# A change to a kernel

A Trainium2 kernel in Tile for eight cores. Each change is traced through the code before it is run; then its result is given, and at the end why.

## The inputs

From the reference program:

~~~python
kernel_name = 'mk_conv_seq_d1_conv_nhwc64_3acdc1'
_drawn_inputs = setup_float32
def setup_float32(seed: int = 0):
    np.random.seed(seed)
    _w = jnp.asarray
    def _rec_inputs():
        import jax
        import jax.numpy as jnp
        _gk = jax.random.key(0)
        x = -0.000125 + 0.9999 * jax.random.normal(jax.random.fold_in(_gk, 1), (8, 128, 512, 64), jnp.float32)
        return x
    x = _rec_inputs()
    def _L0_conv_setup():
        import jax, jax.numpy as jnp
        import numpy as np
        B, C, N, T = (8, 128, 512, 64)
        key = jax.random.key(0)
        ks = jax.random.split(key, 16)
        s = 0.05
        return {'x': jax.random.normal(ks[0], (B, C, N, T), jnp.float32), 'W_w': jax.random.normal(ks[1], (C, C), jnp.float32) * s, 'W_b': jax.random.normal(ks[2], (C,), jnp.float32) * s, 'conv_w': jax.random.normal(ks[3], (C, C), jnp.float32) * s, 'conv_b': jax.random.normal(ks[4], (C,), jnp.float32) * s, 'theta': jax.random.normal(ks[5], (C, C), jnp.float32) * s, 'memory': jax.random.normal(ks[6], (N, C), jnp.float32) * s, 'a_vec': jax.random.uniform(ks[7], (2 * C, 1), jnp.float32) * s, 'cw': jax.random.normal(ks[8], (N, N), jnp.float32) * s, 'cwa': jax.random.normal(ks[9], (N, N), jnp.float32) * s, 'fc_w': jax.random.normal(ks[10], (1, 2), jnp.float32) * s, 'fc_b': jax.random.normal(ks[11], (1,), jnp.float32) * s, 'emb': jax.random.normal(ks[12], (1, C, N, 1), jnp.float32), 'cheb': jax.random.normal(ks[13], (1, N, N), jnp.float32)}
    _L0_conv_all = _L0_conv_setup()
    _L0_conv_in = {k: v for k, v in _L0_conv_all.items() if k in ('W_w', 'W_b', 'conv_w', 'conv_b', 'theta', 'memory', 'a_vec', 'cw', 'cwa', 'fc_w', 'fc_b', 'emb', 'cheb', )}
    del _L0_conv_all
    return {
        "x": x,
        "L0_conv_W_w": _L0_conv_in["W_w"],
        "L0_conv_W_b": _L0_conv_in["W_b"],
        "L0_conv_conv_w": _L0_conv_in["conv_w"],
        "L0_conv_conv_b": _L0_conv_in["conv_b"],
        "L0_conv_theta": _L0_conv_in["theta"],
        "L0_conv_memory": _L0_conv_in["memory"],
        "L0_conv_a_vec": _L0_conv_in["a_vec"],
        "L0_conv_cw": _L0_conv_in["cw"],
        "L0_conv_cwa": _L0_conv_in["cwa"],
        "L0_conv_fc_w": _L0_conv_in["fc_w"],
        "L0_conv_fc_b": _L0_conv_in["fc_b"],
        "L0_conv_emb": _L0_conv_in["emb"],
        "L0_conv_cheb": _L0_conv_in["cheb"],
    }
def setup_float32(seed=0):
    import zlib
    import numpy as np
    out = dict(_drawn_inputs(seed))
    spreads = {}
    factors = {'L0_conv_W_w': 7.439,
     'L0_conv_W_b': 4.09,
     'L0_conv_conv_w': 3.678,
     'L0_conv_theta': 3.4,
     'L0_conv_memory': 200.0,
     'L0_conv_a_vec': 8.0,
     'L0_conv_cw': 8.0,
     'L0_conv_cwa': 200.0,
     'L0_conv_fc_w': 200.0,
     'L0_conv_conv_b': 8.0}
    for name, (base, spread) in spreads.items():
        noise = np.random.default_rng([zlib.crc32(name.encode()), seed]).standard_normal(out[name].shape)
        drawn = base * np.exp(spread * noise) if base else spread * noise
        out[name] = jnp.asarray(drawn.astype(out[name].dtype))
    for name, factor in factors.items():
        out[name] = (out[name] * factor).astype(out[name].dtype)
    return out
def setup_inputs():
    return {k: jnp.asarray(v).astype(jnp.bfloat16) for k, v in setup_float32(0).items()}
~~~

## The kernel

This version passes the check below.

~~~python
from concourse import mybir, bass, masks
from concourse.libnrt import get_dma_mask_from_physical, logical_to_physical_core_id
BF = mybir.dt.bfloat16
F32 = mybir.dt.float32
I32 = mybir.dt.int32
ALU = mybir.AluOpType
ACT = mybir.ActivationFunctionType
AX = mybir.AxisListType
C, N, T = 128, 512, 64
SCALE = 1.0 / (128.0 ** 0.5)
NDROP = N - int(N * 0.8)
MC = 128
SC = 32
TQ = 16
NB = 4
STEPS = N // SC
NS0, NS1 = 6, 2
RS, NST = 5, 3
NL = 12
ALAG, KLAG = 2, 2
NEG = -3.0e38
W = 8
DAMP = (1.0, 1.0, 0.8, 0.6)
def input_shard_spec():
    quarter = ("core_b", "hbm")
    return {
        "x": ("core_a", None, None, quarter),
        "L0_conv_cw": (quarter, None),
        "L0_conv_cwa": (quarter, None),
    }
def kernel(tc, ins, outs):
    nc = tc.nc
    x, out = ins["x"], outs[0]
    SP, POOL, DVE = mybir.EngineType.SP, mybir.EngineType.Pool, mybir.EngineType.DVE
    from contextlib import ExitStack
    with ExitStack() as es:
        big = es.enter_context(tc.sbuf_pool(name="big", bufs=1))
        cst = es.enter_context(tc.sbuf_pool(name="cst", bufs=1))
        wk = es.enter_context(tc.sbuf_pool(name="wk", bufs=1))
        sm = es.enter_context(tc.sbuf_pool(name="sm", bufs=2))
        rxp = es.enter_context(tc.sbuf_pool(name="rx", bufs=1))
        psb = es.enter_context(tc.psum_pool(name="psb", bufs=2))
        pss = es.enter_context(tc.psum_pool(name="pss", bufs=4))
        es.enter_context(tc.manual_schedule())
        xs = [big.tile([128, N, TQ], BF, name=f"x{k}") for k in range(NB)]
        rx = [rxp.tile([128, SC * T], BF, name=f"r{i}") for i in range(RS)]
        pieces = [rxp.tile([128, 3, SC * TQ], BF, name=f"pc{i}") for i in range(NS0)]
        staging = [rxp.tile([128, SC, T], BF, name=f"st{i}") for i in range(NST)]
        hpr = [rxp.tile([128, 3, N], F32, name=f"hpr{i}") for i in range(2)]
        adjs = [rxp.tile([128, 4, N], BF, name=f"adj{i}") for i in range(2)]
        hps = [rxp.tile([128, N], F32, name=f"hp{i}") for i in range(2)]
        wraw = {k: cst.tile([128, 128], BF, name="raw" + k) for k in ("W_w", "theta", "conv_w")}
        vec = cst.tile([128, 4], BF, name="vec")
        memr = cst.tile([128, 4, 128], BF, name="memr")
        fcr = cst.tile([128, 3], BF, name="fcr")
        cwn = cst.tile([128, N], BF, name="cwn")
        cwan = cst.tile([128, N], BF, name="cwan")
        embt = cst.tile([128, N], BF, name="embt")
        nc.scalar.dma_start(out=wraw["W_w"][:], in_=ins["L0_conv_W_w"][:, :])
        for j in range(4):
            nc.sync.dma_start(out=xs[0][:, j * 128:(j + 1) * 128, :], in_=x[0][:, j * 128:(j + 1) * 128, :])
        nc.scalar.dma_start(out=vec[:, 0:1], in_=ins["L0_conv_W_b"].rearrange("(p o) -> p o", o=1))
        nc.scalar.dma_start(out=vec[:, 1:2], in_=ins["L0_conv_a_vec"][0:128, :])
        nc.scalar.dma_start(out=vec[:, 2:3], in_=ins["L0_conv_a_vec"][128:256, :])
        nc.scalar.dma_start(out=vec[:, 3:4], in_=ins["L0_conv_conv_b"].rearrange("(p o) -> p o", o=1))
        for k in ("theta", "conv_w"):
            nc.sync.dma_start(out=wraw[k][:], in_=ins["L0_conv_" + k][:, :])
        nc.sync.dma_start(out=memr[:], in_=ins["L0_conv_memory"].rearrange("(a p) c -> p a c", p=128))
        nc.scalar.dma_start(out=fcr[:, 0:2], in_=ins["L0_conv_fc_w"][:, :].broadcast_to([128, 2]))
        nc.scalar.dma_start(out=fcr[:, 2:3], in_=ins["L0_conv_fc_b"].rearrange("(p o) -> p o", o=1).broadcast_to([128, 1]))
        nc.sync.dma_start(out=cwn[:], in_=ins["L0_conv_cw"][:, :])
        nc.sync.dma_start(out=cwan[:], in_=ins["L0_conv_cwa"][:, :])
        nc.sync.dma_start(out=embt[:], in_=ins["L0_conv_emb"][0, :, :, 0])
        ident = cst.tile([128, 128], BF, name="ident")
        masks.make_identity(nc, ident[:])
        def transpose_to(dst, src):
            pt = pss.tile([128, 128], BF, name="ps")
            nc.tensor.transpose(pt[:], src, ident[:])
            nc.vector.tensor_copy(dst, pt[:])
        def hpart(k):
            ph = pss.tile([128, N], F32, name="ps")
            for i in range(4):
                for t in range(TQ):
                    nc.tensor.matmul(ph[:, i * 128:(i + 1) * 128], WwT[:], xs[k][:, i * 128:(i + 1) * 128, t], start=(i == 0 and t == 0), stop=(t == TQ - 1), skip_group_check=True)
            nc.scalar.copy(hps[k % 2][:], ph[:])
        warm = pss.tile([128, 128], F32, name="ps")
        for _ in range(36):
            nc.tensor.matmul(warm[:], ident[:], ident[:], start=True, stop=True)
        WwT = cst.tile([128, 128], BF, name="WwT")
        thT = cst.tile([128, 128], BF, name="thT")
        cvT = cst.tile([128, 128], BF, name="cvT")
        transpose_to(WwT[:], wraw["W_w"][:])
        hpart(0)
        vf = cst.tile([128, 4], F32, name="vf")
        nc.vector.tensor_copy(vf[:], vec[:])
        wb64 = cst.tile([128, 1], F32, name="wb64")
        nc.vector.tensor_scalar_mul(wb64[:], vf[:, 0:1], float(T))
        a2b = cst.tile([128, 128], F32, name="a2b")
        nc.vector.memset(a2b[:], 1.0)
        nc.vector.tensor_scalar_mul(a2b[:], a2b[:], vf[:, 2:3])
        transpose_to(thT[:], wraw["theta"][:])
        transpose_to(cvT[:], wraw["conv_w"][:])
        memT = cst.tile([128, N], F32, name="memT")
        for i in range(4):
            transpose_to(memT[:, i * 128:(i + 1) * 128], memr[:, i, :])
        P2T = cst.tile([128, 128], BF, name="P2T")
        PT = cst.tile([128, 128], BF, name="PT")
        brow = cst.tile([1, 128], BF, name="brow")
        pa = pss.tile([128, 128], F32, name="ps")
        nc.tensor.matmul(pa[:], thT[:], cvT[:], start=True, stop=True)
        nc.vector.tensor_copy(P2T[:], pa[:])
        pb = pss.tile([128, 128], F32, name="ps")
        nc.tensor.matmul(pb[:], wraw["W_w"][:], P2T[:], start=True, stop=True)
        nc.vector.tensor_copy(PT[:], pb[:])
        pc = pss.tile([1, 128], F32, name="ps")
        nc.tensor.matmul(pc[:], vec[:, 0:1], P2T[:], start=True, stop=True)
        nc.vector.tensor_copy(brow[:], pc[:])
        fcf = cst.tile([128, 3], F32, name="fcf")
        nc.vector.tensor_copy(fcf[:], fcr[:])
        nc.vector.tensor_scalar_mul(cwn[:], cwn[:], -1.0)
        nc.vector.tensor_scalar_mul(cwan[:], cwan[:], -1.0)
        embx = cst.tile([128, N, 8], BF, name="embx")
        onesr = cst.tile([1, 128], BF, name="onesr")
        nc.vector.memset(onesr[:], 1.0)
        onec = cst.tile([128, 1], F32, name="onec")
        nc.vector.memset(onec[:], 1.0)
        newton = cst.tile([128, 1 + len(DAMP)], F32, name="newton")
        for n, v in enumerate((1.8 / N,) + tuple(7.4 / N / N * g for g in DAMP)):
            nc.vector.memset(newton[:, n:n + 1], v)
        iota = cst.tile([128, 2 * W], F32, name="iota")
        for n in range(2 * W):
            nc.gpsimd.memset(iota[:, n:n + 1], float(n))
        qv = (nc.vector.partition_id() % 4) * 128
        def mix(k, y, i):
            for q in range(TQ // 4):
                py = pss.tile([128, 4, 128], F32, name="ps")
                for j in range(4):
                    nc.tensor.matmul(py[:, j, :], xs[k][:, i * 128:(i + 1) * 128, q * 4 + j], PT[:], start=(j == 0), stop=False, skip_group_check=True)
                nc.tensor.matmul(py[:], onesr[:], brow[:, None, :].broadcast_to([1, 4, 128]), start=False, stop=True, skip_group_check=True)
                nc.scalar.copy(y[:, i, q * 4:(q + 1) * 4, :], py[:])
        def ytile():
            return wk.tile([128, 4, TQ, 128], BF, name="y", bufs=2)
        def adjacency(k):
            hr = hpr[k % 2]
            h = wk.tile([128, N], F32, name="h")
            nc.vector.scalar_tensor_tensor(h[:], hps[k % 2][:], wb64[:], hr[:, 0, :], ALU.add, ALU.add)
            nc.vector.tensor_add(h[:], h[:], hr[:, 1, :])
            nc.vector.tensor_add(h[:], h[:], hr[:, 2, :])
            hl = wk.tile([128, 128], F32, name="hl")
            nc.vector.tensor_copy(hl[:], h[:, bass.ds(qv, 128)])
            mx = sm.tile([128, 2], F32, name="mx")
            nm = sm.tile([128, 2], F32, name="nm")
            s = sm.tile([128, 2], F32, name="s")
            r = sm.tile([128, 2], F32, name="r")
            E = []
            for j, rhs in enumerate((memT, h)):
                l = pss.tile([128, N], F32, name="ps")
                nc.tensor.matmul(l[:], hl[:], rhs[:], start=True, stop=True)
                yield f"l{j}"
                Ej = wk.tile([128, N], F32, name=f"E{j}")
                nc.vector.tensor_scalar(Ej[:], l[:], 0.0, 0.0, ALU.max, ALU.max, accum_out=mx[:, j:j + 1])
                nc.vector.tensor_scalar_mul(nm[:, j:j + 1], mx[:, j:j + 1], -SCALE)
                nc.scalar.activation(Ej[:], Ej[:], ACT.Exp, bias=nm[:, j:j + 1], scale=SCALE, accum_out=s[:, j:j + 1])
                E.append(Ej)
                yield f"e{j}"
            pw1 = pss.tile([128, 1], F32, name="ps")
            nc.tensor.matmul(pw1[:], hl[:], vf[:, 1:2], start=True, stop=True)
            pw2 = pss.tile([128, N], F32, name="ps")
            nc.tensor.matmul(pw2[:], a2b[:], h[:], start=True, stop=True)
            wh1 = sm.tile([128, 1], F32, name="wh1")
            nc.vector.tensor_copy(wh1[:], pw1[:])
            nc.vector.reciprocal(r[:, 0:1], s[:, 0:1])
            aw = wk.tile([128, N], F32, name="aw")
            nc.vector.scalar_tensor_tensor(aw[:], pw2[:], wh1[:], cwn[:], ALU.add, ALU.mult)
            nc.vector.tensor_mul(r[:, 0:1], r[:, 0:1], fcf[:, 0:1])
            yield "aw"
            if k == 0:
                for kk in range(1, NB):
                    nc.scalar.dma_start(out=xs[kk][:], in_=x[kk])
            nc.vector.tensor_scalar(E[0][:], E[0][:], r[:, 0:1], fcf[:, 2:3], ALU.mult, ALU.add)
            nc.vector.reciprocal(r[:, 1:2], s[:, 1:2])
            nc.vector.tensor_mul(E[0][:], E[0][:], cwan[:])
            nc.vector.tensor_mul(r[:, 1:2], r[:, 1:2], fcf[:, 1:2])
            nc.vector.tensor_add(E[0][:], E[0][:], aw[:])
            nc.vector.scalar_tensor_tensor(E[1][:], E[1][:], r[:, 1:2], cwan[:], ALU.mult, ALU.mult)
            ng = aw
            mn = sm.tile([128, 1], F32, name="mn")
            nc.vector.tensor_tensor_reduce(ng[:], E[1][:], E[0][:], 1.0, 3.0e38, ALU.add, ALU.min, mn[:])
            S = sm.tile([128, 1], F32, name="S")
            rs = sm.tile([128, 1], F32, name="rs")
            Ef, cut = E
            nc.scalar.activation(Ef[:], ng[:], ACT.Exp, bias=mn[:], scale=-1.0, accum_out=S[:])
            yield "ng"
            sa = sm.tile([128, 1], F32, name="sa")
            steps_ = sm.tile([128, 1 + len(DAMP)], F32, name="nw")
            nc.vector.tensor_scalar(cut[:], ng[:], 0.0, 0.0, ALU.max, ALU.add, accum_out=sa[:])
            nc.vector.tensor_scalar_mul(steps_[:], newton[:], sa[:])
            t = steps_[:, 0:1]
            for n in range(len(DAMP)):
                d = sm.tile([128, 1], F32, name="d")
                nc.vector.tensor_scalar(cut[:], ng[:], t, -float(NDROP - W), ALU.is_gt, ALU.add, accum_out=d[:])
                tn = sm.tile([128, 1], F32, name="tn")
                nc.vector.scalar_tensor_tensor(tn[:], d[:], steps_[:, 1 + n:2 + n], t, ALU.mult, ALU.add)
                t = tn[:]
            left = sm.tile([128, 1], F32, name="left")
            nc.vector.tensor_scalar(cut[:], ng[:], t, float(NDROP), ALU.is_gt, ALU.subtract, accum_out=left[:])
            dev = sm.tile([128, 1], F32, name="dev")
            off = sm.tile([128, 1], F32, name="off")
            nc.vector.tensor_scalar(dev[:], left[:], -float(W), None, ALU.add)
            nc.vector.scalar_tensor_tensor(dev[:], dev[:], 1.0, dev[:], ALU.mult, ALU.mult)
            nc.vector.tensor_scalar(off[:], dev[:], float(W * W), None, ALU.is_gt)
            yield "off"
            poff = pss.tile([1, 1], F32, name="ps")
            nc.tensor.matmul(poff[:], off[:], onec[:], start=True, stop=True)
            never = sm.tile([128, 2 * W], F32, name="never")
            nc.vector.tensor_scalar(never[:], iota[:], left[:], 3.0e38, ALU.is_ge, ALU.mult)
            nc.vector.scalar_tensor_tensor(cut[:], cut[:], NEG, ng[:], ALU.mult, ALU.add)
            nc.vector.reciprocal(rs[:], S[:])
            nc.scalar.activation(Ef[:], Ef[:], ACT.Copy, scale=rs[:])
            noff = sm.tile([1, 1], I32, name="noff")
            m8 = sm.tile([128, 8], F32, name="m8")
            for i in range(2 * W // 8):
                nc.vector.max(m8[:], cut[:])
                nc.vector.tensor_add(m8[:], m8[:], never[:, 8 * i:8 * i + 8])
                nc.vector.match_replace(cut[:], m8[:], cut[:], NEG)
                if i == 0:
                    nc.vector.tensor_copy(noff[:], poff[:])
            fall = nc.values_load(noff[0:1, 0:1], engines=[DVE], min_val=0, max_val=128, skip_runtime_bounds_check_because="a count of rows of a 128-row tile")
            with tc.If(fall > 0):
                for i in range(-(-NDROP // 8)):
                    nc.vector.max(m8[:], cut[:] if i else ng[:])
                    if 8 * (i + 1) > NDROP:
                        nc.vector.memset(m8[:, NDROP - 8 * i:8], 3.0e38)
                    nc.vector.match_replace(cut[:], m8[:], cut[:] if i else ng[:], NEG)
            ng = cut
            aos[k] = wk.tile([128, N], BF, name="ao", bufs=2)
            nc.vector.scalar_tensor_tensor(aos[k][:], ng[:], -1.0e38, Ef[:], ALU.is_gt, ALU.mult)
        def until(stages, mark):
            for m in stages:
                if m == mark:
                    return
        units = [(m0, SC, 0, TQ) for m0 in range(0, MC, SC)]
        units += [(m0, MC, t0, 8) for m0 in range(MC, N, MC) for t0 in range(0, TQ, 8)]
        def unit_pe(k, y, u):
            m0, mw, t0, tw = units[u]
            adj = adjs[k % 2]
            po = psb.tile([128, 1024], F32, name="pb")
            pv = po[:, :tw * mw].rearrange("p (t m) -> p t m", t=tw)
            per = 512 // mw
            for tt in range(tw):
                for i in range(4):
                    nc.tensor.matmul(pv[:, tt, :], y[:, i, t0 + tt, :], adj[:, i, m0:m0 + mw], start=(tt % per == 0 and i == 0), stop=(tt % per == per - 1 and i == 3), skip_group_check=True)
            tmp = wk.tile([128, 1024], BF, name="tmp", bufs=3)
            nc.scalar.activation(tmp[:, :tw * mw].rearrange("p (m t) -> p m t", t=tw), pv.rearrange("p t m -> p m t"), ACT.Identity, bias=vf[:, 3:4])
            return tmp
        def unit_mul(u, tmp):
            m0, mw, t0, tw = units[u]
            tv = tmp[:, :tw * mw].rearrange("p (m a t) -> p m a t", t=8, a=tw // 8)
            ev = embx[:, m0:m0 + mw, :]
            nc.vector.tensor_mul(tv, tv, ev[:, :, None, :].broadcast_to([128, mw, tw // 8, 8]))
        def unit_add(k, u, tmp):
            m0, mw, t0, tw = units[u]
            xsl = xs[k][:, m0:m0 + mw, t0:t0 + tw]
            nc.vector.tensor_add(xsl, tmp[:, :tw * mw].rearrange("p (m t) -> p m t", t=tw), xsl)
        total = NB * STEPS
        n_sems = NS0 + NS0 // 2 + 4 * NS1 + 2 * RS + 4 * NB + NL
        aos = {}
        shared = [t[:] for t in rx + pieces + hpr + adjs]
        with tc.collective(replica_groups=[list(range(8))], sems=n_sems, shared_outs=shared) as cc:
            sems = list(cc.sems)
            def take(n):
                r = sems[:n]
                del sems[:n]
                return r
            psem, pcred0, pcred1, rsem, rcred, hsem, asem, hdone, adone, lanes = take(NS0), take(NS0 // 2), take(4 * NS1), take(RS), take(RS), take(NB), take(NB), take(NB), take(NB), take(NL)
            state = {}
            def exchange(events, on_rank0=None):
                for arm in tc.SwitchCoreId([POOL, SP], n=128):
                    rank = arm.logical % 8
                    j, q = divmod(rank, 4)
                    phys = [logical_to_physical_core_id(arm.logical - rank + r, arm.node_id_4, trn_type="TRN2") for r in range(8)]
                    def mask(a, b):
                        return get_dma_mask_from_physical(phys[a], phys[b])
                    count, pending = state.setdefault(arm.logical, ([0], {}))
                    def settle(lane):
                        inc, srcs = pending.pop(lane)
                        cc.wait_inc(lanes[lane], inc, acquire_for_writing=srcs, block_collective=True)
                    def lane_for(inc, srcs):
                        lane = count[0] % NL
                        count[0] += 1
                        if lane in pending:
                            settle(lane)
                        pending[lane] = inc, srcs
                        return lanes[lane]
                    def settle_sends_of(tiles):
                        names = {t.tensor.name for t in tiles}
                        for lane in [l for l, (_, srcs) in pending.items() if any(x.tensor.name in names for x in srcs)]:
                            settle(lane)
                    def send(dst, src, sem, r, done=None):
                        m = mask(rank, r)
                        cc.remote_dma(dst, src, remote_sem=sem, dma_engine_mask=m, pid=phys[r] % 8, routing_id=arm.pa.rid, local_sem=done or lane_for(m.bit_count(), [src]))
                    def credit(sem, r, tiles):
                        cc.remote_sem_update(sem, dma_engine_mask=1 << (mask(rank, r).bit_length() - 1), release=tiles, pid=phys[r] % 8, routing_id=arm.pa.rid, local_sem=lane_for(1, []))
                    def arrivals(peers):
                        return sum(mask(4 * j + p, rank).bit_count() for p in peers)
                    def sent(done, tiles, v):
                        cc.wait_inc(done[v], sum(mask(rank, 4 * j + p).bit_count() for p in peers), acquire_for_writing=[tiles[v % len(tiles)][:]] if tiles is hps else [tiles[v][:]], block_collective=True)
                    peers = [(q + d) % 4 for d in range(1, 4)]
                    for kind, v in (on_rank0 if on_rank0 and rank == 0 else events):
                        if kind == "H":
                            for p in peers:
                                send(hpr[v % 2][:, q - (q > p), :], hps[v % 2][:], hsem[v], 4 * j + p, hdone[v])
                            if v > 1:
                                sent(adone, aos, v - 2)
                            cc.wait_inc(hsem[v], arrivals(peers), acquire=[hpr[v % 2][:]])
                        elif kind == "B":
                            adj = adjs[v % 2]
                            for p in peers:
                                send(adj[:, q, :], aos[v][:], asem[v], 4 * j + p, adone[v])
                            nc.gpsimd.tensor_copy(adj[:, q, :].bitcast(F32), aos[v][:].bitcast(F32))
                            sent(hdone, hps, v)
                            cc.wait_inc(asem[v], arrivals(peers), acquire=[adj[:]])
                            pass
                        if kind in "HB":
                            continue
                        if kind == "end":
                            for v in range(NB - 2, NB):
                                sent(adone, aos, v)
                            break
                        k, c = divmod(v, STEPS)
                        a = v % 4 if j else 0
                        turn = v // 4 if j else v
                        ns = NS1 if j else NS0
                        sl = turn % ns
                        pc = pcred1[a * NS1 + sl] if j else pcred0[sl // 2]
                        turns = total // 4 if j else total
                        if kind == "S" and q != a:
                            if turn >= ns and (j or turn % 2 == 0):
                                cc.wait_inc(pc, 1, block_collective=True)
                            send(pieces[sl][:, q - (q > a), :], xs[k][:, c * SC:(c + 1) * SC, :].rearrange("p m t -> p (m t)"), psem[sl], 4 * j + a)
                        if kind == ("A" if j else "S") and q == a:
                            st = staging[turn % NST]
                            settle_sends_of([st[:]])
                            cc.wait_inc(psem[sl], arrivals(peers), acquire=[pieces[sl][:]])
                            for p in [q] + peers:
                                src = xs[k][:, c * SC:(c + 1) * SC, :] if p == q else pieces[sl][:, p - (p > q), :].rearrange("p (m t) -> p m t", t=TQ)
                                nc.gpsimd.tensor_copy(st[:, :, p * TQ:(p + 1) * TQ].bitcast(F32), src.bitcast(F32))
                            if j and turn + ns < turns:
                                for p in peers:
                                    credit(pc, 4 * j + p, [pieces[sl][:]])
                            if not j and turn % 2 and turn - 1 + ns < turns:
                                for p in peers:
                                    credit(pc, p, [pieces[sl - 1][:], pieces[sl][:]])
                            rs = v % RS
                            flat = st[:].rearrange("p m t -> p (m t)")
                            if j:
                                if v >= RS:
                                    cc.wait_inc(rcred[rs], 1, block_collective=True)
                                send(rx[rs][:], flat, rsem[rs], 0)
                            else:
                                cols = slice(c * SC * T, (c + 1) * SC * T)
                                nc.sync.dma_start(out=out[k].rearrange("e m t -> e (m t)")[:, cols], in_=flat)
                                cc.wait_inc(rsem[rs], mask(4 + v % 4, 0).bit_count(), acquire=[rx[rs][:]])
                                nc.sync.dma_start(out=out[4 + k].rearrange("e m t -> e (m t)")[:, cols], in_=rx[rs][:])
                        if kind == "K" and rank == 0 and v + RS < total:
                            credit(rcred[v % RS], 4 + (v + RS) % 4, [rx[v % RS][:]])
                    if events and events[-1][0] == "end":
                        for lane in list(pending):
                            settle(lane)
            def steps(p0, p1, lag=ALAG):
                ev = []
                for p in range(p0, p1):
                    ev.append(("S", p))
                    if p - lag >= p0:
                        ev.append(("A", p - lag))
                    if p >= KLAG:
                        ev.append(("K", p - KLAG))
                return ev + [("A", p) for p in range(p1 - lag, p1)]
            y = ytile()
            exchange([("H", 0)])
            mix(0, y, 0)
            stages = adjacency(0)
            nc.gpsimd.tensor_copy(embx[:], embt[:, :, None].broadcast_to([128, N, 8]))
            until(stages, "ng")
            mix(0, y, 1)
            mix(0, y, 2)
            until(stages, None)
            mix(0, y, 3)
            hpart(1)
            exchange([("B", 0), ("H", 1)])
            stages = adjacency(1)
            until(stages, "e0")
            for k in range(NB):
                p0 = k * STEPS
                last = k + 1 == NB
                pos = {u: unit_pe(k, y, u) for u in range(2)}
                def finish(u):
                    unit_mul(u, pos[u])
                    unit_add(k, u, pos.pop(u))
                    if u + 2 < len(units):
                        pos[u + 2] = unit_pe(k, y, u + 2)
                if last:
                    for u in range(10):
                        finish(u)
                        if u == 3:
                            exchange(steps(p0, p0 + 4, 1))
                        if u in (5, 7):
                            exchange(steps(p0 + 2 * u - 6, p0 + 2 * u - 2))
                    exchange(steps(p0 + 12, total) + [("end", 0)])
                    break
                yn = ytile()
                until(stages, "l1")
                finish(0)
                finish(1)
                until(stages, "e1")
                finish(2)
                finish(3)
                exchange(steps(p0, p0 + 4, 1))
                finish(4)
                finish(5)
                exchange(steps(p0 + 4, p0 + 8))
                until(stages, "ng")
                if k + 2 < NB:
                    hpart(k + 2)
                until(stages, "off")
                finish(6)
                until(stages, None)
                exchange([("B", k + 1)] + [("H", k + 2)] * (k + 2 < NB))
                finish(7)
                exchange(steps(p0 + 8, p0 + 12))
                mix(k + 1, yn, 0)
                mix(k + 1, yn, 1)
                finish(8)
                finish(9)
                mix(k + 1, yn, 2)
                mix(k + 1, yn, 3)
                exchange(steps(p0 + 12, p0 + 16))
                if k + 2 < NB:
                    stages = adjacency(k + 2)
                    until(stages, "e0")
                y = yn
~~~

## The check

Each version is built for the chip and then run in the instruction-level simulator with its race detector on. The run must end, and the outputs must be finite and agree with the reference within bounds. A version can fail by a data race, a semaphore race, a deadlock, NaN or inf, wrong values, a read of memory that it has not written, or a refusal by the build. The simulator fills memory that was never written with NaN and refuses most reads of bytes that still belong to an earlier tile. Tile gives a tile its slot at its first write; tiles of one tag take their slots in the order in which the code first writes them, while other ready work may be reordered; a deadlock over slots is found when the kernel is built.

## Change 1, to the kernel above

~~~diff
--- before.py
+++ after.py
@@ -312,6 +312,7 @@
                                 send(hpr[v % 2][:, q - (q > p), :], hps[v % 2][:], hsem[v], 4 * j + p, hdone[v])
                             if v > 1:
                                 sent(adone, aos, v - 2)
+                        elif kind == "h":
                             cc.wait_inc(hsem[v], arrivals(peers), acquire=[hpr[v % 2][:]])
                         elif kind == "B":
                             adj = adjs[v % 2]
@@ -319,9 +320,10 @@
                                 send(adj[:, q, :], aos[v][:], asem[v], 4 * j + p, adone[v])
                             nc.gpsimd.tensor_copy(adj[:, q, :].bitcast(F32), aos[v][:].bitcast(F32))
                             sent(hdone, hps, v)
+                        elif kind == "b":
+                            adj = adjs[v % 2]
                             cc.wait_inc(asem[v], arrivals(peers), acquire=[adj[:]])
-                            pass
-                        if kind in "HB":
+                        if kind in "HhBb":
                             continue
                         if kind == "end":
                             for v in range(NB - 2, NB):
@@ -377,19 +379,20 @@
                         ev.append(("K", p - KLAG))
                 return ev + [("A", p) for p in range(p1 - lag, p1)]
             y = ytile()
-            exchange([("H", 0)])
+            exchange([("H", 0), ("h", 0)])
             mix(0, y, 0)
             stages = adjacency(0)
             nc.gpsimd.tensor_copy(embx[:], embt[:, :, None].broadcast_to([128, N, 8]))
+            until(stages, "aw")
+            mix(0, y, 1)
             until(stages, "ng")
-            mix(0, y, 1)
             mix(0, y, 2)
+            hpart(1)
             until(stages, None)
             mix(0, y, 3)
-            hpart(1)
-            exchange([("B", 0), ("H", 1)])
+            exchange([("B", 0), ("b", 0)])
+            exchange([("H", 1)])
             stages = adjacency(1)
-            until(stages, "e0")
             for k in range(NB):
                 p0 = k * STEPS
                 last = k + 1 == NB
@@ -409,33 +412,38 @@
                     exchange(steps(p0 + 12, total) + [("end", 0)])
                     break
                 yn = ytile()
-                until(stages, "l1")
+                if k == 0:
+                    exchange([("h", 1)])
                 finish(0)
                 finish(1)
-                until(stages, "e1")
+                if k == 0:
+                    until(stages, "l1")
                 finish(2)
                 finish(3)
                 exchange(steps(p0, p0 + 4, 1))
+                until(stages, "e1")
                 finish(4)
+                until(stages, "aw")
                 finish(5)
                 exchange(steps(p0 + 4, p0 + 8))
                 until(stages, "ng")
-                if k + 2 < NB:
-                    hpart(k + 2)
+                mix(k + 1, yn, 0)
                 until(stages, "off")
                 finish(6)
                 until(stages, None)
-                exchange([("B", k + 1)] + [("H", k + 2)] * (k + 2 < NB))
+                exchange([("B", k + 1)] + steps(p0 + 8, p0 + 10, 1))
                 finish(7)
-                exchange(steps(p0 + 8, p0 + 12))
-                mix(k + 1, yn, 0)
                 mix(k + 1, yn, 1)
+                exchange([("b", k + 1)])
                 finish(8)
+                mix(k + 1, yn, 2)
                 finish(9)
-                mix(k + 1, yn, 2)
+                if k + 2 < NB:
+                    hpart(k + 2)
                 mix(k + 1, yn, 3)
-                exchange(steps(p0 + 12, p0 + 16))
+                exchange(steps(p0 + 10, p0 + 16))
                 if k + 2 < NB:
+                    exchange([("H", k + 2), ("h", k + 2)])
                     stages = adjacency(k + 2)
                     until(stages, "e0")
                 y = yn
~~~

### Trace

1. Hunks in order.
- H/h split: the wait on `hsem[v]`, acquiring `hpr[v % 2]`, moves to an event "h".
- B/b split: the wait on `asem[v]`, acquiring `adjs[v % 2]`, moves to an event "b". The `continue` test covers all four kinds.
- Prologue: "h" 0 follows "H" 0. A stop at "aw" is added, and `hpart(1)` (tag "ps", `hps[1]`) comes before the end of `adjacency(0)`. "H" 1 has its own exchange and the `until(stages, "e0")` is gone.
- Loop head: "h" 1 is at k = 0 only. "l1" is reached after `finish(1)` at k = 0 only, and "e1" and "aw" come later.
- Loop middle: `mix(k + 1, yn, 0)` comes after "ng". "B" k+1 is joined with `steps(p0 + 8, p0 + 10, 1)`, placed before `finish(7)`. "b" k+1 comes before `finish(8)`.
- Loop tail: `hpart(k + 2)` comes after `finish(9)`, then `steps(p0 + 10, p0 + 16)`, then "H" and "h" k+2 before `adjacency(k + 2)`.

2. Are all "h" waits ahead of the reads of `hpr`? `adjacency(0)` runs after "h" 0. `adjacency(1)` is a generator whose body starts only at `until(stages, "l1")` at k = 0, after `exchange([("h", 1)])`. `adjacency(2)` and `adjacency(3)` start after `("h", k + 2)`. Every v from 0 to 3 has one H and one h. This closes.

3. Can a peer overwrite `hpr[0]` with H 2 while this core still reads it for v = 0? The H 2 send comes after "b" 1 on the sender, which waits on `asem[1]` for all three peers. Each peer's B 1 carries `aos[1]`, made by DVE after it read `hpr[0]` in `adjacency(0)`. H 3 stands after "b" 2 in the same way. Ordered.

4. `hps` reuse: `hpart(2)` writes `hps[0]` at the end of k = 0. `sent(hdone, hps, 0)` ran in "B" 0, and `adjacency(0)` is finished. `hpart(3)` writes `hps[1]` at the end of k = 1, and `sent(hdone, hps, 1)` ran in "B" 1 at k = 0. `aos[2]` takes the slot of `aos[0]`; H 2 waits `adone[0]` before `adjacency(2)` starts. These close.

5. `adjs` reuse: B 2 at k = 1 writes peers' `adjs[0]`, last read by their `unit_pe(0, y, 9)`. The sender has by then passed the steps through p = 23. In group 1 it has received pieces for columns that follow units 8 and 9 of k = 0. In group 0 it has taken rank 0's credits, which follow arrivals from all peers for p = 16 and 17; those depend on `unit_pe(1, ...)`, later on the peers' PE. "B" still precedes the new steps in its exchange, so this chain is unchanged. The local reads at k+1 follow "b" k+1.

6. PSUM slots, tag "ps" with four: `adjacency` holds an `l` tile only at the "l0" and "l1" yields. At k = 0 the "l1" hold spans `finish(2)` and `finish(3)`, which allocate only "pb" tiles. At "aw", "ng" and "off" nothing of tag "ps" is held, because `poff` is allocated after "off" and read before the end. `mix(k + 1, yn, 0)` after "ng" reuses the y slot last read by units of k-1, all issued earlier on PE. No slot cycle appears.

7. Which columns do the moved steps need? `units` holds u = 0 to 3 with m0 = 0, 32, 64, 96 and t 0 to 15. Then u = 4, 5 have m0 = 128 with t0 = 0, 8; u = 6, 7 have m0 = 256 with t0 = 0, 8; u = 8, 9 have m0 = 384. Step p0 + 8 has c = 8 and reads `xs[k][:, c * SC:(c + 1) * SC, :]`, columns 256 to 287 and all 16 t. Step p0 + 9 reads columns 288 to 319. Both need units 6 and 7.

8. Is unit 7 added before that read? The new text is `finish(6)`, `until(stages, None)`, `exchange([("B", k + 1)] + steps(p0 + 8, p0 + 10, 1))`, `finish(7)`. `finish(7)` calls `unit_add(k, 7, ...)`, which writes `xs[k][:, 256:384, 8:16]`. `unit_pe(k, y, 7)` was issued at `finish(5)`, but that fills only `tmp`. So at k = 0 steps 8 and 9 send columns 256 to 319 with t 8 to 15 still holding plain x. The events are S 8, K 6, S 9, A 8, K 7, A 9, and nothing sends these columns again. The same holds for k = 1 and k = 2. The last iteration is safe: its steps p0 + 8 to p0 + 11 run at u = 7, after `finish(7)`.

9. Is the later DVE write ordered behind the remote read of the same bytes? `send` issues `cc.remote_dma` with source `xs[k][:, 256:288, :]` and a lane semaphore. Its completion is seen only by `settle`, whose `acquire_for_writing=srcs` hands the source back to writers. The code does this explicitly for staging (`settle_sends_of([st[:]])`), `hps` and `aos` (`sent`) before rewriting each. For `xs` no such call stands between the send and `finish(7)`. An `xs` lane settles only when `lane_for` comes round 12 lanes later, or at "end".

10. Could the lane come round within this exchange? For rank 5 (j = 1, q = 1), p = 8 gives a = 0, so it sends one piece on a lane. At p = 9 a = 1, so it is the owner: it takes three credit lanes if turn 2 + 2 < 16, which holds, plus one for the rx send. That is five lanes, fewer than twelve. For rank 1 (j = 0) there are two piece sends, at p = 8 and 9, and no others. The lane of p = 8 stays pending past `finish(7)`.

11. Does another wait order it? The owner's arrival wait is on the owner's core. Rank 1's later credit wait belongs to later turns. The DMA page of the Trainium skill says data movement is known complete only by the full completion semaphore, so having issued the send proves nothing about its source reads. DVE's write of t 8 to 15 can therefore overlap the DMA's reading of those bytes.

12. Owner cores read their own part with `nc.gpsimd.tensor_copy`, an ordinary tracked access. There the later add waits, and the result is only stale. Those stale values would also fail the comparison, since the units' contribution is missing from columns 256 to 319, local t 8 to 15, for k = 0 to 2.

13. Remaining steps: `steps(p0 + 10, p0 + 16)` follows `finish(9)`, so its columns are complete. A 8 and A 9 both occur in the first part, and K runs through 7 there and from 8 in the second. No event is lost, and the credit order per slot is kept, so no hang follows.

14. Ranking: the unsettled remote reads of `xs[k]` against `unit_add(k, 7)` are met first, while the kernel runs at k = 0, and the race detector sees the missing order. The stale values are certain too but surface only when outputs are compared. The forecast is a data race, with wrong values as the alternative if the builder orders the add behind the send.

Verdict before the run: it fails with a data race (chance of passing: 3 in 100).

### Result

The version failed with a data race.

~~~text
concourse.bass_interp.WorkerRaceCondition: Worker process crashed during simulation: 3 (exit code 1), 4 (exit code 1)
Worker 3 raised bass_rust.RaceCondition: Single-core race (core 2)
READ(x0_117) without proper synchronization with prior op WRITE(x0_117) which is DVE instruction #130, but this READ is only synchronized with DVE instructions through #128. The current op is SDMA packets on hostgen queue block 1 (after this core's REBASE #1) engines 0,1,2,3,4,5,6,7,8,9,10,11,12,13,14,15 (#21 on engine 0).
Prior Instruction I-8551 : DVE TensorTensor wait:S[Pool_88]>=58 out=[dt.bfloat16@x0_117_set+4104:[[8192, 128], [16, 128], [1, 8]]] in=[dt.bfloat16@tmp_4506_set:[[1024, 128], [1, 1024]], dt.bfloat16@x0_117_set+4104:[[8192, 128], [16, 128], [1, 8]]] op=AluOpType.add  update:S[DVE_88]++1 layer=timed_kernel
Current Instruction I-6725 :  PL RemoteDMAHostgenTriggerAnt wait:S[DMAHW1_88]>=32 out=[dt.bfloat16@pc2_128_set+512:[[1536, 128], [1, 512]]] in=[dt.bfloat16@x0_117_set+4096:[[8192, 128], [1, 512]]] local_sem_update=SyncUpdate(sync_type='semaphore', id=152, ant_name='collective_51_88', update_mode='sem-add-imm', update_value=16, update_reg=None) dma_engine_masks=[65535] alu_ops=[0] n_srcs=[1] n_dsts=[1] dst_core_ids=[4] dst_routing_ids=[0] dst_write_sems=[103] dst_write_sem_names=['collective_2_88'] src_core_ids=[256] src_read_sems=[256] src_read_sem_names=['']  layer=timed_kernel
Prior Instruction Traceback:
File "kernel.py", line 435, in kernel
finish(7)
File "kernel.py", line 402, in finish
unit_add(k, u, pos.pop(u))
File "kernel.py", line 264, in unit_add
nc.vector.tensor_add(xsl, tmp[:, :tw * mw].rearrange("p (m t) -> p m t", t=tw), xsl)
Current Instruction Traceback:
File "kernel.py", line 4
~~~

## Trying a fix

Steps 8 to 10 found it. On core 2, `x0_117`+4096, 512 elements, is S 8's source, columns 256 to 287, bound for `pc2`+512. DVE #130 at +4104 is `unit_add(0, 7)`; the read is ordered only through #128. The current traceback is cut.

~~~diff
--- before.py
+++ after.py
@@ -432,6 +432,7 @@
                 finish(6)
                 until(stages, None)
-                exchange([("B", k + 1)] + steps(p0 + 8, p0 + 10, 1))
+                exchange([("B", k + 1)])
                 finish(7)
+                exchange(steps(p0 + 8, p0 + 10, 1))
                 mix(k + 1, yn, 1)
                 exchange([("b", k + 1)])
~~~

B keeps its early place, while steps 8 and 9 follow `finish(7)`, so every read of columns 256 to 319, remote or by Pool, comes after both halves are added. Steps 10 to 15 already follow their units. Every event keeps its order within the collective, so credits and lanes keep their counts; one more exchange per iteration adds no semaphore. The risk left is a race hidden in the moved H, h or b events, whose chains close in the code. Chance of passing: 86 in 100.

The patched version passed the check.

The run confirms that the send after `finish(7)` passes the check; the patched version was not run on a chip. The patch cures the fault: S 8 and S 9 read finished columns, and so do the owners' copies. It gives up starting steps 8 and 9 before unit 7 is added; "B" k+1 keeps its early place. The code shows no other place to mend.

## Why change 1 failed

The deciding rule comes from the code and the settled behaviour of `cc.wait_inc`: a later write to the source of a remote send that passes `local_sem=`, as all sends here do, waits for the send's reads only if a `cc.wait_inc` declared that source before it (here in `acquire_for_writing`) or another chain of waits orders it, and for `xs` only `settle(lane)` does so. Before the change the program order protected these lines, with `finish(7)` ahead of the steps. A chip is harmed too: the DMA page of the Trainium skill takes completion only from the full count, and owner cores copy the unfinished half by plain program order.

The trace in hindsight. The forecast was right. Step 9 decided it, with step 7 giving the columns and step 10 showing that no lane is reused in time; these hold. Step 8 finds the right bytes and order of lines, but is too firm that the remote sends carry plain x: the message names the WRITE of `unit_add(0, 7)` as the prior operation, so in this run the send on core 2 read after the add. With no order between the two, either value can be sent. Step 3 reaches a true end by a false reason: the wait on `asem[1]` in "b" 1 has no `block_collective`, so it executes nothing and holds no send; it is later reads or writes of `adjs[1]` that wait for the count. H 2 is ordered through its data instead: `hpart(2)` follows `unit_pe(0, y, 9)` on PE, which reads `adjs[0]` only after the peers' `aos[0]` have landed, and each peer made `aos[0]` after its reads of `hpr[0]`. H 3 is ordered in the same way through `adjs[1]` and `hpart(3)`. The result settles the doubt in step 14: the builder does not order the add behind the send's reads. The owner's stale copy in step 12 was not shown by the failing run, which ended before outputs were compared, and the patched version lacks it, since the copies also move after `finish(7)`.

To carry over. When a remote send is moved earlier past compute that updates its source in place, map its column and t range to the last update of those bytes, and check whether an `acquire_for_writing` on that source is declared before that update, or another chain of waits orders the update after the send's reads. Where the receiver needs the updated values, the send must come after the update in any case.
